# A change to a kernel

A Trainium2 kernel in raw Bass. Each change is traced through the code before it is run; then its result is given, and at the end why.

## The inputs

From the reference program:

~~~python
kernel_name = 'mk_prb_d1_jaxref_r4_b26716'
_drawn_inputs = setup_inputs
def setup_inputs(seed: int=0):
    np.random.seed(seed)
    _w = jnp.asarray
    def _L0_attn_setup():
        import jax, jax.numpy as jnp
        import numpy as np
        import math
        D_MODEL = 512
        NUM_HEADS = 16
        HEAD_DIM = D_MODEL // NUM_HEADS
        key = jax.random.key(seed)
        k_x, k_wqkv, k_bqkv, k_wo, k_bo = jax.random.split(key, 5)
        B, S = (2, 512)
        scale = 1.0 / math.sqrt(D_MODEL)
        return {'x': jax.random.normal(k_x, (B, S, D_MODEL), dtype=jnp.float32), 'w_qkv': jax.random.normal(k_wqkv, (3 * D_MODEL, D_MODEL), dtype=jnp.float32) * scale, 'b_qkv': jax.random.normal(k_bqkv, (3 * D_MODEL,), dtype=jnp.float32) * 0.01, 'w_out': jax.random.normal(k_wo, (D_MODEL, D_MODEL), dtype=jnp.float32) * scale, 'b_out': jax.random.normal(k_bo, (D_MODEL,), dtype=jnp.float32) * 0.01}
    _L0_attn_in = _L0_attn_setup()
    def _L0_ffn_setup():
        import jax, jax.numpy as jnp
        import numpy as np
        HIDDEN = 512
        INTER = 1408
        B, S = (2, 512)
        def _ternary(key, shape):
            return jax.random.randint(key, shape, -1, 2).astype(jnp.float32)
        key = jax.random.key(seed)
        ks = jax.random.split(key, 7)
        x = jax.random.normal(ks[0], (B, S, HIDDEN), dtype=jnp.float32)
        gate_w = _ternary(ks[1], (INTER, HIDDEN))
        up_w = _ternary(ks[2], (INTER, HIDDEN))
        down_w = _ternary(ks[3], (HIDDEN, INTER))
        gate_s = jax.random.uniform(ks[4], (INTER,), minval=0.01, maxval=0.1, dtype=jnp.float32)
        up_s = jax.random.uniform(ks[5], (INTER,), minval=0.01, maxval=0.1, dtype=jnp.float32)
        down_s = jax.random.uniform(ks[6], (HIDDEN,), minval=0.01, maxval=0.1, dtype=jnp.float32)
        return {'x': x, 'gate_w': gate_w, 'up_w': up_w, 'down_w': down_w, 'gate_s': gate_s, 'up_s': up_s, 'down_s': down_s}
    _L0_ffn_in = _L0_ffn_setup()
    _d = {'L0_attn_x': _L0_attn_in['x'], 'L0_attn_w_qkv': _L0_attn_in['w_qkv'], 'L0_attn_b_qkv': _L0_attn_in['b_qkv'], 'L0_attn_w_out': _L0_attn_in['w_out'], 'L0_attn_b_out': _L0_attn_in['b_out'], 'L0_ffn_gate_w': _L0_ffn_in['gate_w'], 'L0_ffn_up_w': _L0_ffn_in['up_w'], 'L0_ffn_down_w': _L0_ffn_in['down_w'], 'L0_ffn_gate_s': _L0_ffn_in['gate_s'], 'L0_ffn_up_s': _L0_ffn_in['up_s'], 'L0_ffn_down_s': _L0_ffn_in['down_s']}
    _x0 = _d['L0_attn_x']
    _d['L0_attn_x'] = jax.random.normal(jax.random.fold_in(jax.random.key(seed), 1), (16, 512, 512), dtype=_x0.dtype)
    del _x0
    return _d
def setup_inputs(seed=0):
    import zlib
    import numpy as np
    out = dict(_drawn_inputs(seed))
    spreads = {}
    factors = {'L0_attn_b_qkv': 8.0, 'L0_attn_b_out': 8.0}
    for name, (base, spread) in spreads.items():
        noise = np.random.default_rng([zlib.crc32(name.encode()), seed]).standard_normal(out[name].shape)
        drawn = base * np.exp(spread * noise) if base else spread * noise
        out[name] = jnp.asarray(drawn.astype(out[name].dtype))
    for name, factor in factors.items():
        out[name] = (out[name] * factor).astype(out[name].dtype)
    return out
~~~

## The kernel

This version passes the check below. Parts that the changes do not touch are left out, as marked.

~~~python
from contextlib import ExitStack
import math
import concourse.bass as bass
from concourse import mybir
F32 = mybir.dt.float32
F16 = mybir.dt.float16
I32 = mybir.dt.int32
ALU = mybir.AluOpType
ACT = mybir.ActivationFunctionType
AX = mybir.AxisListType.X
ABSMAX = bass.bass_isa.ReduceOp.absmax
P = 128
B, S, D = 16, 512, 512
H, HD = 16, 32
FF = 1408
EPS = 1e-5
DC = D // P
TT = S // P
NT = FF // P
QK = 2 * D // P
E3 = 3 * D
HG = P // HD
KQ = 3 * HD
MROWS = 2
KS_ROWS = KQ + MROWS
MSCALE = 1024.0
BIGHALF = 32768.0
OW = 66
HSHIFT = 2.0 ** -7
# ... lines 30 to 36 stand in the diff
    qk_hi=QK, v_hi=TT, max_stored=H, exp_done=H, p_hi=H, o_lo_part=H, tanh_done=NT, h_hi=NT,
    attn_t_done=DC, x_t_done=DC,
    qk_lo=QK, v_biased=TT, v_lo=TT, block_max=4 * H, max_hi=H, max_lo=H, gated=NT, hidden=NT, h_lo=NT,
    o_recip=H, o_sum=H, o_norm=H, o_hi=H, o_lo=H,
# ... lines 41 to 60 stand in the diff
            return ctx.enter_context(nc.sbuf_tensor(name, shape, dt))
        weights = sb("weights", [P, 2 * (DC * (E3 + D + 2 * FF) + NT * D)], F16)
# ... lines 63 to 69 stand in the diff
        ident = sb("ident", [P, P], F16)
        big_ident = sb("big_ident", [P, P], F16)
        future = sb("future", [P, P], F16)
        bqk = sb("bqk", [P, QK])
        gs = sb("gs", [P, NT])
        us = sb("us", [P, NT])
        tanh_scale = sb("tanh_scale", [P, NT])
        h_scale = sb("h_scale", [P, NT])
# ... lines 78 to 81 left out
        cst = sb("cst", [P, 8])
# ... lines 83 to 89 left out
        minus_max = sb("minus_max", [P, TT])
        max_hl = sb("max_hl", [P, TT, 2], F16)
        o_lo_sb = sb("o_lo_sb", [P, TT, HD])
        o_tmp = sb("o_tmp", [P, TT, HD])
        l_recip = sb("l_recip", [P, TT])
        ps = ctx.enter_context(nc.psum_tensor("ps", [P, 8, 512], F32))
        ps_flat = ps[:, :, :].rearrange("p b n -> p (b n)")
# ... lines 97 to 99 left out
        o_ht = o_p + n_p
        o_oh = o_ht + n_h
        def area(offset, n):
            return arena[:, offset:offset + n]
        ks = area(o_ks, n_stack).rearrange("p (s n) -> p s n", s=H)
        qs = area(o_qs, n_stack).rearrange("p (s n) -> p s n", s=H)
        vv = area(o_vv, n_v).rearrange("p (k h w) -> p k h w", k=TT, h=H)
        p32 = [area(o_p + 2 * PW * i, 2 * PW).bitcast(F32) for i in range(2)]
        p32_blocks = [area(o_p + 2 * PW * i, 2 * 3 * 512).bitcast(F32)
                      .rearrange("p (a n) -> p a n", a=3)[:, :, 0:P] for i in range(2)]
# ... lines 110 to 116 stand in the diff
        res = area(o_vv, 2 * TT * D).bitcast(F32).rearrange("p (t n) -> p t n", t=TT)
        x_in = area(o_p, 2 * TT * D).bitcast(F32).rearrange("p (t n) -> p t n", t=TT)
        x_hl = area(o_p + 2 * TT * D, 2 * TT * D).rearrange("p (w t n) -> p w t n", w=2, t=TT)
        sizes = [DC * E3, DC * D, DC * FF, DC * FF, NT * D]
# ... lines 121 to 124 left out
        wqkv, wout, wgate, wup, wdown = [[wview(i, w, c) for w in range(2)]
                                         for i, c in enumerate([DC, DC, DC, DC, NT])]
# ... lines 127 to 130 left out
        sem = {n: ctx.enter_context(nc.semaphore(n)) for n in PER}
        weights_loaded = [ctx.enter_context(nc.semaphore(f"weights_loaded{i}")) for i in range(5)]
        smalls_loaded = ctx.enter_context(nc.semaphore("smalls_loaded"))
        matrix_max = ctx.enter_context(nc.semaphore("matrix_max"))
        max_reduced = ctx.enter_context(nc.semaphore("max_reduced"))
        scales_done = ctx.enter_context(nc.semaphore("scales_done"))
        w_hi_done = ctx.enter_context(nc.semaphore("w_hi_done"))
        w_lo_done = ctx.enter_context(nc.semaphore("w_lo_done"))
        lo_found = ctx.enter_context(nc.semaphore("lo_found"))
        flags_done = ctx.enter_context(nc.semaphore("flags_done"))
        consts_done = ctx.enter_context(nc.semaphore("consts_done"))
        wait_over = {e: ctx.enter_context(nc.semaphore(f"wait_over_{e}")) for e in ("dve", "pool")}
        block = ctx.enter_context(nc.Block())
        PREP = [0, 2, 3, 1, 4]
        N_SCALES = 3
        N_SCALES_ALL = 14
        N_CONSTS = 8
        @block.sync
        def _(sp):
# ... lines 150 to 156 left out
            ]):
                sp.dma_start(dst, src, allow_slow_non_contiguous=True).then_inc(smalls_loaded, 16)
            for i in PREP:
                if i == 4:
                    sp.wait_ge(w_lo_done, 1)
                sp.dma_start(staged[i].rearrange("p (c n) -> p c n", c=chunks[i]),
                             sources[i].rearrange("(c p) n -> p c n", p=P)).then_inc(weights_loaded[i], 16)
# ... lines 164 to 176 stand in the diff
                for t in range(TT):
                    sp.dma_start(res[:, t, :], x[b].rearrange("(t p) n -> p t n", p=P)[:, t, :])\
                      .then_inc(sem["res_loaded"], 16)
                for t in range(TT):
                    sp.wait_ge(sem["out_added"], at(b, "out_added", t + 1))
                    sp.dma_start(out[b].rearrange("(t p) n -> p t n", p=P)[:, t, :], res[:, t, :])\
                      .then_inc(sem["out_stored"], 16)
# ... lines 184 to 187 left out
            sp.wait_ge(sem["out_stored"], B * PER["out_stored"])
        @block.tensor
        def _(pe):
            def mm(o, l, r, start, stop):
                return nc.tensor.matmul(o, lhsT=l, rhs=r, start=start, stop=stop, skip_group_check=True)
# ... lines 193 to 209 left out
            gu_has_lo = pe.value_load(lo_flag[0:1, 0:1].bitcast(I32))
            down_has_lo = pe.value_load(lo_flag[0:1, 1:2].bitcast(I32))
            def three(o, wts, rhs_of, wsl, n):
                for k, (a, v) in enumerate([(0, 0), (1, 0), (0, 1)]):
# ... lines 214 to 250 stand in the diff
                    for n, (qts) in enumerate([(3,), (0, 2), (1,)]):
                        if n == 2 and s > 0:
                            pe.wait_ge(sem["exp_done"], at(b, "exp_done", s))
                        for qt in qts:
                            bank, col = AOFF[qt]
                            w = (qt + 1) * P
                            mm(ps[:, bank, col:col + w], qs[0:KQ, s, qt * P:(qt + 1) * P],
                               ks[0:KQ, s, 0:w], True, False)
                            last = mm(ps[:, bank, col + w - P:col + w], big_ident[:, :], future[:, :], False, True)
                        last.then_inc(sem["max_scores_ready"], 1)
                def max_rows(s):
                    pe.wait_ge(sem["max_lo"], at(b, "max_lo", s + 1))
                    for qt in range(TT):
                        last = mm(ps[0:MROWS, 3, qt * P:(qt + 1) * P], max_hl[:, qt, :], ident[:, :], True, True)
                    last.then_inc(sem["max_rows_ready"], 1)
                def scores(s):
                    pe.wait_ge(sem["max_stored"], at(b, "max_stored", s + 1))
                    for kt in (0, 1, 3, 2):
                        w = S - kt * P
                        last = mm(ps_flat[:, POFF[kt]:POFF[kt] + w], ks[0:KS_ROWS, s, kt * P:(kt + 1) * P],
# ... lines 271 to 277 stand in the diff
                    else:
                        pe.wait_ge(sem["o_sum"], at(b, "o_sum", s))
                    pe.wait_ge(sem["p_lo"], at(b, "p_lo", s + 1))
                    for qt in range(TT):
                        for kt in range(qt + 1):
                            cols = slice(POFF[kt] + (qt - kt) * P, POFF[kt] + (qt - kt + 1) * P)
                            mm(ps[:, 5, qt * OW:(qt + 1) * OW], ph[s % 2][:, cols], vv[:, kt, h, :], kt == 0, False)
# ... lines 285 to 328 stand in the diff
                    pe.wait_ge(sem["hidden"], at(b, "hidden", NT))
                    for c in range(DC):
                        for w in range(2):
                            for t in range(TT):
                                last = nc.tensor.transpose(
# ... lines 334 to 336 left out
                def project(t):
                    pe.wait_ge(sem["ffn_scaled"], at(b, "ffn_scaled", t + 1))
                    if t == 0:
                        pe.wait_ge(sem["attn_t_done"], at(b, "attn_t_done", DC))
                    toks = slice(t * P, (t + 1) * P)
                    for k, (a, v) in enumerate([(0, 0), (1, 0), (0, 1)]):
                        for c in range(DC):
# ... lines 344 to 353 stand in the diff
                if not last_row:
                    turn_x(b + 1)
                project(2)
# ... lines 357 to 362 left out
        def _(act):
# ... lines 364 to 370 left out
            def keep_x(b, first):
                if not first:
                    act.wait_ge(sem["up_ready"], at(b - 1, "up_ready", NT))
                for c in range(DC):
                    act.wait_ge(sem["x_turned"], at(b, "x_turned", c + 1))
                    nc.scalar.copy(x_t[:, c, :, :].rearrange("p w n -> p (w n)"),
# ... lines 377 to 432 stand in the diff
                        act.wait_ge(sem["scores_ready"], at(b, "scores_ready", H))
                    nc.scalar.copy(o_t[:, c, :, :].rearrange("p w n -> p (w n)"),
                                   ps[:, 4 + c, :].bitcast(F16)).then_inc(sem["attn_t_done"], 1)
                if not last_row:
# ... lines 437 to 442 left out
        def _(dve):
# ... lines 444 to 507 left out
                dve.wait_ge(sem["x_loaded"], at(b, "x_loaded", 16))
# ... lines 509 to 515 left out
            def normalise(b, t):
                dve.wait_ge(sem["ln_rstd"], at(b, "ln_rstd", 1))
                v.tensor_scalar(x_in[:, t, :], x_in[:, t, :], moments[:, t, 0:1], rstd[:, t:t + 1],
                                ALU.subtract, ALU.mult).then_inc(sem["ln_norm"], 1)
                dve.wait_ge(sem["ln_norm"], at(b, "ln_norm", t + 1))
                v.tensor_copy(x_hl[:, 0, t, :], x_in[:, t, :]).then_inc(sem["ln_hi"], 1)
                dve.wait_ge(sem["ln_hi"], at(b, "ln_hi", t + 1))
                v.tensor_tensor(x_hl[:, 1, t, :], x_in[:, t, :], x_hl[:, 0, t, :], ALU.subtract)\
                    .then_inc(sem["ln_lo"], 1)
            layernorm(0, True)
# ... lines 526 to 593 stand in the diff
                                           in1=ffn_out[:, t, :], op0=ALU.mult, op1=ALU.add)\
                        .then_inc(sem["both_added"], 1)
                    dve.wait_ge(sem["both_added"], at(b, "both_added", t + 1))
                    dve.wait_ge(sem["x_plus_bias"], at(b, "x_plus_bias", t + 1))
# ... lines 598 to 614 stand in the diff
                    combine(t)
            row(0, False)
            with dve.Fori(1, B - 1) as b:
# ... lines 618 to 620 left out
        def _(pool):
# ... lines 622 to 649 left out
                    pool.wait_ge(sem["out_stored"], at(b - 1, "out_stored", 16 * TT))
                edge = vv[:, :, :, HD:HD + 2].rearrange("p k h w -> p (k h) w")
                pool.wait_ge(sem["x_t_done"], at(b, "x_t_done", DC)).then_inc(wait_over["pool"], 1)
# ... lines 653 to 658 left out
                    g.tensor_tensor(pl[s % 2], p32[s % 2], ph[s % 2], ALU.subtract).then_inc(sem["p_lo"], 1)
# ... lines 660 to 663 left out
                        pool.wait_ge(sem["exp_done"], at(b, "exp_done", s + 1)).then_inc(wait_over["pool"], 1)
# ... lines 665 to 673 left out
                    pool.wait_ge(sem["res_loaded"], at(b, "res_loaded", 16 * TT))
# ... lines 675 to 679 left out
            row(B - 1, True)
def kernel(L0_attn_x, L0_attn_w_qkv, L0_attn_b_qkv, L0_attn_w_out, L0_attn_b_out, L0_ffn_gate_w, L0_ffn_up_w,
           L0_ffn_down_w, L0_ffn_gate_s, L0_ffn_up_s, L0_ffn_down_s):
# ... lines 683 to 689 stand in the diff
        "gate_t": np.asarray(L0_ffn_gate_w).T, "up_t": np.asarray(L0_ffn_up_w).T,
        "down_t": np.asarray(L0_ffn_down_w).T,
# ... lines 692 to 699 left out
~~~

## The check

Each version is built for the chip and then run in the instruction-level simulator with its race detector on. The run must end, and the outputs must be finite and agree with the reference within bounds. A version can fail by a data race, a semaphore race, a deadlock, NaN or inf, wrong values, a read of memory that it has not written, or a refusal by the build. The simulator fills memory that was never written with NaN and refuses most reads of bytes that still belong to an earlier tile.

## Change 1, to the kernel above

~~~diff
--- before.py
+++ after.py
@@ -30,7 +30,30 @@
 PW = 1280
 POFF = [0, 512, 1024, 896]
 AOFF = [(4, 0), (2, 256), (4, 128), (3, 0)]
-N_STACK_DMA = 12
+PARTS = dict(v=3, q=3, k=3, g=2, u=2)
+QK_BEFORE = {1: 1, 3: 2, 5: 3}
+ITEMS = [("v", 2), ("v", 3)]
+for f in range(NT):
+    if f in QK_BEFORE:
+        ITEMS += [("q", QK_BEFORE[f]), ("k", QK_BEFORE[f])]
+    ITEMS += [("g", f), ("u", f)]
+STEPS = range(-1, H + 1)
+PLACES = {-1: (3, 3, 2)} | {s: (2, 1, 1) for s in range(H - 1)}
+def lay_out():
+    parts = [(n, k) for n, (kind, _) in enumerate(ITEMS) for k in range(PARTS[kind])]
+    placed, ends = {}, {}
+    for step, counts in PLACES.items():
+        for place, count in enumerate(counts):
+            placed[step, place], parts = parts[:count], parts[count:]
+            for n, k in placed[step, place]:
+                if k == PARTS[ITEMS[n][0]] - 1:
+                    ends.setdefault((step, place), []).append(n)
+    assert not parts
+    return placed, ends
+PLACED, ENDS = lay_out()
+def qk_count(kind, t):
+    return 2 * t + (kind == "k") + 1
+STACK_DMAS = 6
 PER = dict(
     qk_ready=QK, v_ready=TT, max_scores_ready=3 * H, max_rows_ready=H, scores_ready=H, pv_ready=H,
     gate_ready=NT, up_ready=NT, down_ready=TT, proj_ready=TT, attn_turned=DC, x_turned=DC,
@@ -41,20 +64,14 @@
     ffn_scaled=TT, both_added=TT, out_added=TT,
     ln_stats=TT, ln_moments=TT, ln_vareps=1, ln_norm=TT, ln_hi=TT, ln_lo=TT, ln_rstd=1,
     masked=H, p_lo=H, ones_set=1, x_plus_bias=TT,
-    q_stacked=16 * N_STACK_DMA, k_stacked=16 * N_STACK_DMA, x_loaded=16, res_loaded=16 * TT,
+    stacked0=16 * STACK_DMAS * DC, stacked1=16 * STACK_DMAS * DC, stacked2=16 * STACK_DMAS * DC,
+    stacked3=16 * STACK_DMAS * DC, x_loaded=16, res_loaded=16 * TT,
     out_stored=16 * TT,
 )
 LN_SEMS = {"ln_stats", "ln_moments", "ln_vareps", "ln_norm", "ln_hi", "ln_lo", "ln_rstd", "x_loaded",
            "x_turned", "x_t_done"}
 def at(b, name, n):
     return b * PER[name] + n
-def gate_step(f):
-    return -1 + (f * H) // NT
-STEPS = range(-1, H + 1)
-GATE_AT = {gate_step(f): f for f in range(NT)}
-UP_AT = {gate_step(f) + 1: f for f in range(NT)}
-def head_of(slot):
-    return (slot % DC) * HG + slot // DC
 def block_program(nc, x, w_qkv_t, b_qkv, w_out_t, b_out, gate_t, up_t, down_t, gate_s, up_s, down_s, out):
     with ExitStack() as ctx:
         def sb(name, shape, dt=F32):
@@ -63,7 +80,8 @@
         x_t = sb("x_t", [P, DC, 2, S], F16)
         n_stack, n_v, n_p, n_h, n_o = H * S, TT * H * OW, 8 * PW, 2 * NT * S, 2 * TT * D
         arena = sb("arena", [P, 2 * n_stack + n_v + n_p + n_h + n_o], F16)
-        hidden_tmp = sb("hidden_tmp", [P, S])
+        stage = sb("stage", [P, 2, 2, 2, S], F16)
+        hidden_tmp = sb("hidden_tmp", [P, 2, S])
         bout_bc = sb("bout_bc", [P, D])
         downs_bc = sb("downs_bc", [P, D])
         bv_bc = sb("bv_bc", [P, D])
@@ -110,7 +128,6 @@
         ph = [area(o_p + 4 * PW + PW * i, PW) for i in range(2)]
         pl = [area(o_p + 6 * PW + PW * i, PW) for i in range(2)]
         h_t = area(o_ht, n_h).rearrange("p (w i n) -> p w i n", w=2, i=NT)
-        stage = area(o_ht, 4 * DC * S).rearrange("p (s w t n) -> p s w t n", s=2, w=2, t=DC)
         o_hl = area(o_oh, n_o).rearrange("p (w t n) -> p w t n", w=2, t=TT)
         o_t = area(o_qs, 2 * DC * S).rearrange("p (c w n) -> p c w n", c=DC, w=2)
         ffn_out = area(o_qs + 2 * DC * S, 2 * TT * D).bitcast(F32).rearrange("p (t n) -> p t n", t=TT)
@@ -164,13 +181,19 @@
             sp.wait_ge(w_lo_done, 5)
             sp.dma_start(x_in, x[0].rearrange("(t p) n -> p t n", p=P)).then_inc(sem["x_loaded"], 16)
             def row(b, last):
-                for side, (dst, name) in enumerate([(qs, "q_stacked"), (ks, "k_stacked")]):
-                    sp.wait_ge(sem["qk_lo"], at(b, "qk_lo", DC * (side + 1)))
+                for t in range(DC):
                     for j in range(HG):
-                        for g in range(3):
-                            part = [(0, 0, 1), (0, 1, 0)][side][g]
-                            sp.dma_start(dst[g * HD:(g + 1) * HD, j * DC:(j + 1) * DC, :],
-                                         stage[j * HD:(j + 1) * HD, side, part, :, :]).then_inc(sem[name], 16)
+                        name = f"stacked{j}"
+                        if t:
+                            sp.wait_ge(sem[name], at(b, name, 16 * STACK_DMAS * t))
+                        for side, dst in enumerate([qs, ks]):
+                            if j == 0:
+                                sp.wait_ge(sem["qk_lo"], at(b, "qk_lo", 2 * t + side + 1))
+                            for g in range(3):
+                                part = [(0, 0, 1), (0, 1, 0)][side][g]
+                                sp.dma_start(dst[g * HD:(g + 1) * HD, t * HG + j, :],
+                                             stage[j * HD:(j + 1) * HD, t % 2, side, part, :])\
+                                  .then_inc(sem[name], 16)
                 sp.wait_ge(sem["pv_ready"], at(b, "pv_ready", H))
                 if not last:
                     sp.dma_start(x_in, x[b + 1].rearrange("(t p) n -> p t n", p=P)).then_inc(sem["x_loaded"], 16)
@@ -214,37 +237,74 @@
                     for c in range(n):
                         last = mm(o, wts[a][:, c, wsl], rhs_of(v, c), k == 0 and c == 0, k == 2 and c == n - 1)
                 return last
-            def ffn_in(o, wts, i):
-                cols = slice(i * P, (i + 1) * P)
-                for c in range(DC):
-                    mm(o, wts[0][:, c, cols], x_t[:, c, 0, :], c == 0, False)
-                with pe.If(gu_has_lo != 0):
+            def row(b, first, last_row):
+                def qk_part(bank, kind, t, k):
+                    a, v = [(0, 0), (1, 0), (0, 1)][k]
+                    col = (t + (DC if kind == "k" else 0)) * P
                     for c in range(DC):
-                        mm(o, wts[1][:, c, cols], x_t[:, c, 0, :], False, False)
-                for c in range(DC):
-                    last = mm(o, wts[0][:, c, cols], x_t[:, c, 1, :], False, c == DC - 1)
-                return last
-            def row(b, first, last_row):
-                for n in range(QK):
-                    if n == 0:
-                        pe.wait_ge(sem["x_t_done"], at(b, "x_t_done", DC))
-                    if n < 4 and not first:
+                        last = mm(ps[:, bank, :], wqkv[a][:, c, col:col + P], x_t[:, c, v, :],
+                                  k == 0 and c == 0, k == 2 and c == DC - 1)
+                    if k == 2:
+                        last.then_inc(sem["qk_ready"], 1)
+                def v_part(bank, t, k):
+                    a, v = [(0, 0), (1, 0), (0, 1)][k]
+                    for c in range(DC):
+                        last = mm(ps[:, bank, :], x_t[:, c, v, t * P:(t + 1) * P], wqkv[a][:, c, 2 * D:E3],
+                                  k == 0 and c == 0, k == 2 and c == DC - 1)
+                    if k == 2:
+                        last.then_inc(sem["v_ready"], 1)
+                def ffn_part(bank, wts, f, k, name):
+                    cols = slice(f * P, (f + 1) * P)
+                    for c in range(DC):
+                        last = mm(ps[:, bank, :], wts[0][:, c, cols], x_t[:, c, k, :], k == 0 and c == 0,
+                                  k == 1 and c == DC - 1)
+                    if k == 1:
+                        last.then_inc(sem[name], 1)
+                    else:
+                        with pe.If(gu_has_lo != 0):
+                            for c in range(DC):
+                                mm(ps[:, bank, :], wts[1][:, c, cols], x_t[:, c, 0, :], False, False)
+                def bank_read(n):
+                    if n < 2:
+                        return
+                    kind, i = ITEMS[n - 2]
+                    if kind == "v":
+                        pe.wait_ge(sem["v_biased"], at(b, "v_biased", i + 1))
+                    elif kind == "g":
+                        pe.wait_ge(sem["gated"], at(b, "gated", i + 1))
+                    elif kind == "u":
+                        pe.wait_ge(sem["hidden"], at(b, "hidden", i + 1))
+                    else:
+                        pe.wait_ge(sem["qk_lo"], at(b, "qk_lo", qk_count(kind, i)))
+                def fill(step, place):
+                    for n, k in PLACED.get((step, place), []):
+                        kind, i = ITEMS[n]
+                        bank = 6 + n % 2
+                        if k == 0:
+                            bank_read(n)
+                        if kind == "v":
+                            v_part(bank, i, k)
+                        elif kind in "qk":
+                            qk_part(bank, kind, i, k)
+                        elif kind == "g":
+                            ffn_part(bank, wgate, i, k, "gate_ready")
+                        else:
+                            ffn_part(bank, wup, i, k, "up_ready")
+                pe.wait_ge(sem["x_t_done"], at(b, "x_t_done", DC))
+                for n, kind in enumerate("qk"):
+                    if not first:
                         pe.wait_ge(sem["both_added"], at(b - 1, "both_added", n + 1))
-                    if n >= 4:
-                        pe.wait_ge(sem["qk_lo"], at(b, "qk_lo", n - 3))
-                    three(ps[:, n % 4, :], wqkv, lambda v, c: x_t[:, c, v, :], slice(n * P, (n + 1) * P), DC)\
-                        .then_inc(sem["qk_ready"], 1)
-                for t in range(TT):
-                    for k, (a, v) in enumerate([(0, 0), (1, 0), (0, 1)]):
-                        for c in range(DC):
-                            last = mm(ps[:, 4 + t, :], x_t[:, c, v, t * P:(t + 1) * P],
-                                      wqkv[a][:, c, 2 * D:E3], k == 0 and c == 0, k == 2 and c == DC - 1)
-                    last.then_inc(sem["v_ready"], 1)
+                    for k in range(3):
+                        qk_part(n, kind, 0, k)
+                for t in range(2):
+                    for k in range(3):
+                        v_part(4 + t, t, k)
                 def scores_for_max(s):
+                    name = f"stacked{s % HG}"
+                    pe.wait_ge(sem[name], at(b, name, 16 * STACK_DMAS * (s // HG + 1)))
                     if s == 0:
-                        pe.wait_ge(sem["q_stacked"], at(b, "q_stacked", 16 * N_STACK_DMA))
-                        pe.wait_ge(sem["k_stacked"], at(b, "k_stacked", 16 * N_STACK_DMA))
-                        pe.wait_ge(sem["qk_lo"], at(b, "qk_lo", QK))
+                        if not first:
+                            pe.wait_ge(sem["both_added"], at(b - 1, "both_added", 4))
                         pe.wait_ge(sem["v_biased"], at(b, "v_biased", 1))
                     else:
                         pe.wait_ge(sem["max_stored"], at(b, "max_stored", s))
@@ -271,7 +331,7 @@
                                   qs[0:KS_ROWS, s, kt * P:S], True, True)
                     last.then_inc(sem["scores_ready"], 1)
                 def values(s):
-                    h = head_of(s)
+                    h = s
                     if s == 0:
                         pe.wait_ge(sem["v_lo"], at(b, "v_lo", TT))
                         pe.wait_ge(sem["ones_set"], at(b, "ones_set", 1))
@@ -285,44 +345,33 @@
                             last = mm(ps[:, 5, qt * OW:qt * OW + HD + 2], pl[s % 2][:, cols],
                                       vv[:, kt, h, 0:HD + 2], False, kt == qt)
                     last.then_inc(sem["pv_ready"], 1)
-                for step in STEPS:
+                for step in STEPS[:-2]:
                     nxt, val = step + 1, step - 1
-                    if nxt < H:
-                        scores_for_max(nxt)
-                    if step in UP_AT:
-                        f = UP_AT[step]
-                        if f == 0:
-                            pe.wait_ge(sem["v_biased"], at(b, "v_biased", TT))
-                        else:
-                            pe.wait_ge(sem["hidden"], at(b, "hidden", f))
-                        ffn_in(ps[:, 7, :], wup, f).then_inc(sem["up_ready"], 1)
-                    if nxt < H:
-                        max_rows(nxt)
+                    scores_for_max(nxt)
+                    fill(step, 0)
+                    max_rows(nxt)
+                    fill(step, 1)
+                    scores(nxt)
                     if 0 <= val:
                         values(val)
-                    if nxt < H:
-                        scores(nxt)
-                    if step in GATE_AT:
-                        f = GATE_AT[step]
-                        if f == 0:
-                            pe.wait_ge(sem["v_biased"], at(b, "v_biased", TT))
-                        else:
-                            pe.wait_ge(sem["gated"], at(b, "gated", f))
-                        ffn_in(ps[:, 6, :], wgate, f).then_inc(sem["gate_ready"], 1)
+                    fill(step, 2)
                 def down(t):
                     if t == 0:
-                        pe.wait_ge(sem["h_hi"], at(b, "h_hi", NT))
-                        pe.wait_ge(sem["h_lo"], at(b, "h_lo", NT))
+                        pe.wait_ge(sem["h_lo"], at(b, "h_lo", NT - 1))
                         pe.wait_ge(sem["exp_done"], at(b, "exp_done", H))
                         pe.wait_ge(sem["max_stored"], at(b, "max_stored", H))
                     toks = slice(t * P, (t + 1) * P)
-                    for i in range(NT):
-                        mm(ps[:, t, :], h_t[:, 0, i, toks], wdown[0][:, i, :], i == 0, False)
-                    with pe.If(down_has_lo != 0):
-                        for i in range(NT):
-                            mm(ps[:, t, :], h_t[:, 0, i, toks], wdown[1][:, i, :], False, False)
-                    for i in range(NT):
-                        last = mm(ps[:, t, :], h_t[:, 1, i, toks], wdown[0][:, i, :], False, i == NT - 1)
+                    groups = [range(NT - 1), range(NT - 1, NT)] if t == 0 else [range(NT)]
+                    for tiles in groups:
+                        if NT - 1 in tiles:
+                            pe.wait_ge(sem["h_lo"], at(b, "h_lo", NT))
+                        for i in tiles:
+                            mm(ps[:, t, :], h_t[:, 0, i, toks], wdown[0][:, i, :], i == 0, False)
+                        with pe.If(down_has_lo != 0):
+                            for i in tiles:
+                                mm(ps[:, t, :], h_t[:, 0, i, toks], wdown[1][:, i, :], False, False)
+                        for i in tiles:
+                            last = mm(ps[:, t, :], h_t[:, 1, i, toks], wdown[0][:, i, :], False, i == NT - 1)
                     last.then_inc(sem["down_ready"], 1)
                 def turn_attention():
                     pe.wait_ge(sem["o_lo"], at(b, "o_lo", H))
@@ -344,10 +393,12 @@
                             last = mm(ps[:, t, :], o_t[:, c, v, toks], wout[a][:, c, :],
                                       k == 0 and c == 0, k == 2 and c == DC - 1)
                     last.then_inc(sem["proj_ready"], 1)
+                values(H - 2)
                 down(0)
+                values(H - 1)
                 down(1)
+                down(2)
                 turn_attention()
-                down(2)
                 down(3)
                 project(0)
                 project(1)
@@ -377,56 +428,75 @@
                                    ps[:, 4 + c, :].bitcast(F16)).then_inc(sem["x_t_done"], 1)
             keep_x(0, True)
             def row(b, last_row):
-                for n in range(QK):
-                    act.wait_ge(sem["qk_ready"], at(b, "qk_ready", n + 1))
-                    nc.scalar.activation(stage[:, n // DC, 0, n % DC, :], ps[:, n % 4, :], ACT.Identity,
-                                         bias=bqk[:, n:n + 1]).then_inc(sem["qk_hi"], 1)
-                if not (isinstance(b, int) and b == 0):
-                    act.wait_ge(sem["out_stored"], at(b - 1, "out_stored", 16 * TT))
-                for t in range(TT):
+                def qk_hi(bank, kind, t):
+                    n = qk_count(kind, t)
+                    act.wait_ge(sem["qk_ready"], at(b, "qk_ready", n))
+                    tile = t + (DC if kind == "k" else 0)
+                    nc.scalar.activation(stage[:, t % 2, int(kind == "k"), 0, :], ps[:, bank, :], ACT.Identity,
+                                         bias=bqk[:, tile:tile + 1]).then_inc(sem["qk_hi"], 1)
+                def v_hi(t):
                     act.wait_ge(sem["v_biased"], at(b, "v_biased", t + 1))
-                    nc.scalar.copy(vv[:, t, :, 0:HD], hidden_tmp[:, :].rearrange("p (h d) -> p h d", h=H))\
+                    if t == 0 and not (isinstance(b, int) and b == 0):
+                        act.wait_ge(sem["out_stored"], at(b - 1, "out_stored", 16 * TT))
+                    nc.scalar.copy(vv[:, t, :, 0:HD], hidden_tmp[:, t % 2, :].rearrange("p (h d) -> p h d", h=H))\
                         .then_inc(sem["v_hi"], 1)
+                def tanh(bank, f):
+                    act.wait_ge(sem["gate_ready"], at(b, "gate_ready", f + 1))
+                    if f < 2:
+                        act.wait_ge(sem["v_lo"], at(b, "v_lo", TT))
+                    else:
+                        act.wait_ge(sem["h_lo"], at(b, "h_lo", f - 1))
+                    nc.scalar.activation(hidden_tmp[:, f % 2, :], ps[:, bank, :], ACT.Tanh,
+                                         scale=tanh_scale[:, f:f + 1]).then_inc(sem["tanh_done"], 1)
+                def h_hi(f):
+                    act.wait_ge(sem["hidden"], at(b, "hidden", f + 1))
+                    nc.scalar.copy(h_t[:, 0, f, :], hidden_tmp[:, f % 2, :]).then_inc(sem["h_hi"], 1)
+                def first_read(step, place):
+                    for n in ENDS.get((step, place), []):
+                        kind, i = ITEMS[n]
+                        if kind in "qk":
+                            qk_hi(6 + n % 2, kind, i)
+                        elif kind == "g":
+                            tanh(6 + n % 2, i)
+                def second_read(step, place):
+                    for n in ENDS.get((step, place), []):
+                        kind, i = ITEMS[n]
+                        if kind == "v":
+                            v_hi(i)
+                        elif kind == "u":
+                            h_hi(i)
+                qk_hi(0, "q", 0)
+                qk_hi(1, "k", 0)
+                v_hi(0)
+                v_hi(1)
                 for step in STEPS:
                     nxt, val = step + 1, step - 1
+                    first_read(step - 1, 2)
                     if 0 <= step < H:
                         act.wait_ge(sem["masked"], at(b, "masked", step + 1))
                         if step >= 2:
                             act.wait_ge(sem["pv_ready"], at(b, "pv_ready", step - 1))
                         nc.scalar.copy(ph[step % 2], p32[step % 2]).then_inc(sem["p_hi"], 1)
-                    if step - 1 in GATE_AT:
-                        f = GATE_AT[step - 1]
-                        act.wait_ge(sem["gate_ready"], at(b, "gate_ready", f + 1))
-                        if f == 0:
-                            act.wait_ge(sem["v_lo"], at(b, "v_lo", TT))
-                        else:
-                            act.wait_ge(sem["h_lo"], at(b, "h_lo", f))
-                        nc.scalar.activation(hidden_tmp[:, :], ps[:, 6, :], ACT.Tanh,
-                                             scale=tanh_scale[:, f:f + 1]).then_inc(sem["tanh_done"], 1)
+                    first_read(step, 0)
+                    second_read(step - 1, 2)
                     if nxt < H:
                         act.wait_ge(sem["max_rows_ready"], at(b, "max_rows_ready", nxt + 1))
                         nc.scalar.copy(qs[KQ:KS_ROWS, nxt, :], ps[0:MROWS, 3, :]).then_inc(sem["max_stored"], 1)
+                    second_read(step, 0)
+                    first_read(step, 1)
+                    if nxt < H:
+                        act.wait_ge(sem["scores_ready"], at(b, "scores_ready", nxt + 1))
+                        if nxt >= 2:
+                            act.wait_ge(sem["p_lo"], at(b, "p_lo", nxt - 1))
+                        nc.scalar.activation(p32[nxt % 2], ps_flat[:, 0:PW], ACT.Exp,
+                                             scale=cst[:, 0:1]).then_inc(sem["exp_done"], 1)
                     if 0 <= val:
                         act.wait_ge(sem["pv_ready"], at(b, "pv_ready", val + 1))
                         if val:
                             act.wait_ge(sem["o_sum"], at(b, "o_sum", val))
                         nc.scalar.copy(o_lo_sb[:, :, :], ps[:, 5, 0:TT * OW].rearrange(
                             "p (t w) -> p t w", t=TT)[:, :, HD + 2:OW]).then_inc(sem["o_lo_part"], 1)
-                    if nxt < H:
-                        act.wait_ge(sem["scores_ready"], at(b, "scores_ready", nxt + 1))
-                        if nxt >= 2:
-                            act.wait_ge(sem["p_lo"], at(b, "p_lo", nxt - 1))
-                        elif not (isinstance(b, int) and b == 0) or nxt == 0:
-                            act.wait_ge(sem["x_t_done"], at(b, "x_t_done", DC))
-                        nc.scalar.activation(p32[nxt % 2], ps_flat[:, 0:PW], ACT.Exp,
-                                             scale=cst[:, 0:1]).then_inc(sem["exp_done"], 1)
-                    if step in UP_AT:
-                        f = UP_AT[step]
-                        act.wait_ge(sem["hidden"], at(b, "hidden", f + 1))
-                        if f == 0:
-                            act.wait_ge(sem["k_stacked"], at(b, "k_stacked", 16 * N_STACK_DMA))
-                            act.wait_ge(sem["q_stacked"], at(b, "q_stacked", 16 * N_STACK_DMA))
-                        nc.scalar.copy(h_t[:, 0, f, :], hidden_tmp[:, :]).then_inc(sem["h_hi"], 1)
+                    second_read(step, 1)
                 for c in range(DC):
                     act.wait_ge(sem["attn_turned"], at(b, "attn_turned", c + 1))
                     if c == 0:
@@ -526,68 +596,110 @@
             for t in range(TT):
                 normalise(0, t)
             def row(b, last_row):
-                for n in range(QK):
-                    dve.wait_ge(sem["qk_hi"], at(b, "qk_hi", n + 1))
-                    v.scalar_tensor_tensor(out=stage[:, n // DC, 1, n % DC, :], in0=ps[:, n % 4, :],
-                                           scalar=bqk[:, n:n + 1], in1=stage[:, n // DC, 0, n % DC, :],
+                def qk_lo(bank, kind, t):
+                    n = qk_count(kind, t)
+                    dve.wait_ge(sem["qk_hi"], at(b, "qk_hi", n))
+                    tile = t + (DC if kind == "k" else 0)
+                    v.scalar_tensor_tensor(out=stage[:, t % 2, int(kind == "k"), 1, :], in0=ps[:, bank, :],
+                                           scalar=bqk[:, tile:tile + 1],
+                                           in1=stage[:, t % 2, int(kind == "k"), 0, :],
                                            op0=ALU.add, op1=ALU.subtract).then_inc(sem["qk_lo"], 1)
-                for t in range(TT):
+                def v_bias(bank, t):
                     dve.wait_ge(sem["v_ready"], at(b, "v_ready", t + 1))
-                    if t:
-                        dve.wait_ge(sem["v_lo"], at(b, "v_lo", t))
-                    v.tensor_tensor(hidden_tmp[:, :], ps[:, 4 + t, :], bv_bc[:, :], ALU.add)\
+                    if t >= 2:
+                        dve.wait_ge(sem["v_lo"], at(b, "v_lo", t - 1))
+                    v.tensor_tensor(hidden_tmp[:, t % 2, :], ps[:, bank, :], bv_bc[:, :], ALU.add)\
                         .then_inc(sem["v_biased"], 1)
+                def v_lo(t):
                     dve.wait_ge(sem["v_hi"], at(b, "v_hi", t + 1))
-                    v.tensor_tensor(vv[:, t, :, HD + 2:OW], hidden_tmp[:, :].rearrange("p (h d) -> p h d", h=H),
+                    v.tensor_tensor(vv[:, t, :, HD + 2:OW],
+                                    hidden_tmp[:, t % 2, :].rearrange("p (h d) -> p h d", h=H),
                                     vv[:, t, :, 0:HD], ALU.subtract).then_inc(sem["v_lo"], 1)
-                for step in STEPS:
+                def gated(bank, f):
+                    dve.wait_ge(sem["tanh_done"], at(b, "tanh_done", f + 1))
+                    v.scalar_tensor_tensor(out=hidden_tmp[:, f % 2, :], in0=hidden_tmp[:, f % 2, :], scalar=1.0,
+                                           in1=ps[:, bank, :], op0=ALU.add, op1=ALU.mult).then_inc(sem["gated"], 1)
+                def hidden(bank, f):
+                    dve.wait_ge(sem["gated"], at(b, "gated", f + 1))
+                    dve.wait_ge(sem["up_ready"], at(b, "up_ready", f + 1))
+                    v.scalar_tensor_tensor(out=hidden_tmp[:, f % 2, :], in0=hidden_tmp[:, f % 2, :],
+                                           scalar=h_scale[:, f:f + 1], in1=ps[:, bank, :], op0=ALU.mult,
+                                           op1=ALU.mult).then_inc(sem["hidden"], 1)
+                def h_lo(f):
+                    dve.wait_ge(sem["h_hi"], at(b, "h_hi", f + 1))
+                    v.tensor_tensor(h_t[:, 1, f, :], hidden_tmp[:, f % 2, :], h_t[:, 0, f, :], ALU.subtract)\
+                        .then_inc(sem["h_lo"], 1)
+                def first_read(step, place):
+                    for n in ENDS.get((step, place), []):
+                        kind, i = ITEMS[n]
+                        bank = 6 + n % 2
+                        if kind == "v":
+                            v_bias(bank, i)
+                        elif kind in "qk":
+                            qk_lo(bank, kind, i)
+                        elif kind == "g":
+                            gated(bank, i)
+                        else:
+                            hidden(bank, i)
+                def second_read(step, place):
+                    for n in ENDS.get((step, place), []):
+                        kind, i = ITEMS[n]
+                        if kind == "v":
+                            v_lo(i)
+                        elif kind == "u":
+                            h_lo(i)
+                def row_max(s):
+                    for n, qts in enumerate([(3,), (0, 2), (1,)]):
+                        dve.wait_ge(sem["max_scores_ready"], at(b, "max_scores_ready", 3 * s + n + 1))
+                        for qt in qts:
+                            bank, col = AOFF[qt]
+                            v.tensor_reduce(minus_max[:, qt:qt + 1], ps[:, bank, col:col + (qt + 1) * P], AX,
+                                            ALU.max, negate=True).then_inc(sem["block_max"], 1)
+                    dve.wait_ge(sem["block_max"], at(b, "block_max", 4 * s + 4))
+                    v.tensor_scalar(max_hl[:, :, 0], minus_max[:, :], 1.0 / MSCALE, None, ALU.mult)\
+                        .then_inc(sem["max_hi"], 1)
+                    dve.wait_ge(sem["max_hi"], at(b, "max_hi", s + 1))
+                    v.scalar_tensor_tensor(out=max_hl[:, :, 1], in0=minus_max[:, :], scalar=1.0 / MSCALE,
+                                           in1=max_hl[:, :, 0], op0=ALU.mult, op1=ALU.subtract)\
+                        .then_inc(sem["max_lo"], 1)
+                def attention_out(h):
+                    o_ps = ps[:, 5, 0:TT * OW].rearrange("p (t w) -> p t w", t=TT)
+                    cols = slice(h * HD, (h + 1) * HD)
+                    dve.wait_ge(sem["o_lo_part"], at(b, "o_lo_part", h + 1))
+                    v.reciprocal(l_recip[:, :], o_ps[:, :, HD]).then_inc(sem["o_recip"], 1)
+                    v.tensor_tensor(o_tmp[:, :, :], o_ps[:, :, 0:HD], o_lo_sb[:, :, :], ALU.add)\
+                        .then_inc(sem["o_sum"], 1)
+                    dve.wait_ge(sem["o_sum"], at(b, "o_sum", h + 1))
+                    v.tensor_tensor(o_tmp[:, :, :], o_tmp[:, :, :],
+                                    l_recip[:, :].unsqueeze(2).to_broadcast([P, TT, HD]), ALU.mult)\
+                        .then_inc(sem["o_norm"], 1)
+                    dve.wait_ge(sem["o_norm"], at(b, "o_norm", h + 1))
+                    v.tensor_copy(o_hl[:, 0, :, cols], o_tmp[:, :, :]).then_inc(sem["o_hi"], 1)
+                    dve.wait_ge(sem["o_hi"], at(b, "o_hi", h + 1))
+                    v.tensor_tensor(o_hl[:, 1, :, cols], o_tmp[:, :, :], o_hl[:, 0, :, cols], ALU.subtract)\
+                        .then_inc(sem["o_lo"], 1)
+                    dve.wait_ge(sem["o_lo"], at(b, "o_lo", h + 1))
+                qk_lo(0, "q", 0)
+                qk_lo(1, "k", 0)
+                for t in range(2):
+                    v_bias(4 + t, t)
+                for t in range(2):
+                    v_lo(t)
+                for step in STEPS[:-2]:
                     nxt, val = step + 1, step - 1
-                    if nxt < H:
-                        for n, qts in enumerate([(3,), (0, 2), (1,)]):
-                            dve.wait_ge(sem["max_scores_ready"], at(b, "max_scores_ready", 3 * nxt + n + 1))
-                            for qt in qts:
-                                bank, col = AOFF[qt]
-                                v.tensor_reduce(minus_max[:, qt:qt + 1], ps[:, bank, col:col + (qt + 1) * P], AX,
-                                                ALU.max, negate=True).then_inc(sem["block_max"], 1)
-                        dve.wait_ge(sem["block_max"], at(b, "block_max", 4 * nxt + 4))
-                        v.tensor_scalar(max_hl[:, :, 0], minus_max[:, :], 1.0 / MSCALE, None, ALU.mult)\
-                            .then_inc(sem["max_hi"], 1)
-                        dve.wait_ge(sem["max_hi"], at(b, "max_hi", nxt + 1))
-                        v.scalar_tensor_tensor(out=max_hl[:, :, 1], in0=minus_max[:, :], scalar=1.0 / MSCALE,
-                                               in1=max_hl[:, :, 0], op0=ALU.mult, op1=ALU.subtract)\
-                            .then_inc(sem["max_lo"], 1)
-                    if step in UP_AT:
-                        f = UP_AT[step]
-                        dve.wait_ge(sem["tanh_done"], at(b, "tanh_done", f + 1))
-                        v.scalar_tensor_tensor(out=hidden_tmp[:, :], in0=hidden_tmp[:, :], scalar=1.0,
-                                               in1=ps[:, 6, :], op0=ALU.add, op1=ALU.mult).then_inc(sem["gated"], 1)
-                        dve.wait_ge(sem["gated"], at(b, "gated", f + 1))
-                        dve.wait_ge(sem["up_ready"], at(b, "up_ready", f + 1))
-                        v.scalar_tensor_tensor(out=hidden_tmp[:, :], in0=hidden_tmp[:, :],
-                                               scalar=h_scale[:, f:f + 1], in1=ps[:, 7, :], op0=ALU.mult,
-                                               op1=ALU.mult).then_inc(sem["hidden"], 1)
+                    first_read(step - 1, 2)
+                    second_read(step - 1, 1)
+                    row_max(nxt)
+                    first_read(step, 0)
+                    second_read(step - 1, 2)
+                    first_read(step, 1)
+                    second_read(step, 0)
                     if 0 <= val:
-                        h = head_of(val)
-                        o_ps = ps[:, 5, 0:TT * OW].rearrange("p (t w) -> p t w", t=TT)
-                        cols = slice(h * HD, (h + 1) * HD)
-                        dve.wait_ge(sem["o_lo_part"], at(b, "o_lo_part", val + 1))
-                        v.reciprocal(l_recip[:, :], o_ps[:, :, HD]).then_inc(sem["o_recip"], 1)
-                        v.tensor_tensor(o_tmp[:, :, :], o_ps[:, :, 0:HD], o_lo_sb[:, :, :], ALU.add)\
-                            .then_inc(sem["o_sum"], 1)
-                        dve.wait_ge(sem["o_sum"], at(b, "o_sum", val + 1))
-                        v.tensor_tensor(o_tmp[:, :, :], o_tmp[:, :, :],
-                                        l_recip[:, :].unsqueeze(2).to_broadcast([P, TT, HD]), ALU.mult)\
-                            .then_inc(sem["o_norm"], 1)
-                        dve.wait_ge(sem["o_norm"], at(b, "o_norm", val + 1))
-                        v.tensor_copy(o_hl[:, 0, :, cols], o_tmp[:, :, :]).then_inc(sem["o_hi"], 1)
-                        dve.wait_ge(sem["o_hi"], at(b, "o_hi", val + 1))
-                        v.tensor_tensor(o_hl[:, 1, :, cols], o_tmp[:, :, :], o_hl[:, 0, :, cols], ALU.subtract)\
-                            .then_inc(sem["o_lo"], 1)
-                        dve.wait_ge(sem["o_lo"], at(b, "o_lo", val + 1))
-                    if step in UP_AT:
-                        dve.wait_ge(sem["h_hi"], at(b, "h_hi", f + 1))
-                        v.tensor_tensor(h_t[:, 1, f, :], hidden_tmp[:, :], h_t[:, 0, f, :], ALU.subtract)\
-                            .then_inc(sem["h_lo"], 1)
+                        attention_out(val)
+                first_read(H - 2, 2)
+                second_read(H - 2, 1)
+                second_read(H - 2, 2)
+                attention_out(H - 2)
                 def combine(t):
                     dve.wait_ge(sem["proj_ready"], at(b, "proj_ready", t + 1))
                     v.scalar_tensor_tensor(out=ffn_out[:, t, :], in0=ps[:, t, :], scalar=cst[:, 1:2],
@@ -598,17 +710,19 @@
                     v.tensor_tensor(res[:, t, :], res[:, t, :], ffn_out[:, t, :], ALU.add)\
                         .then_inc(sem["out_added"], 1)
                 for t in range(TT):
+                    if t == 3 and not last_row:
+                        for i in range(TT):
+                            normalise(b + 1, i)
                     dve.wait_ge(sem["down_ready"], at(b, "down_ready", t + 1))
                     if t == 0:
                         dve.wait_ge(sem["scores_ready"], at(b, "scores_ready", H))
                     v.scalar_tensor_tensor(out=ffn_out[:, t, :], in0=ps[:, t, :], scalar=cst[:, 2:3],
                                            in1=downs_bc[:, :], op0=ALU.mult, op1=ALU.mult)\
                         .then_inc(sem["ffn_scaled"], 1)
-                    if t == 1 and not last_row:
+                    if t == 0:
+                        attention_out(H - 1)
+                    if t == 2 and not last_row:
                         layernorm(b + 1, False)
-                if not last_row:
-                    for t in range(TT):
-                        normalise(b + 1, t)
                 for t in range(TT):
                     if t == 0:
                         dve.wait_ge(sem["ffn_scaled"], at(b, "ffn_scaled", TT))
@@ -683,7 +797,7 @@
     import numpy as np
     import concourse.bacc as bacc
     from concourse.bass_utils import run_bass_kernel_spmd
-    nc = bacc.Bacc("TRN2", target_bir_lowering=False, num_devices=1)
+    nc = bacc.Bacc("TRN2", target_bir_lowering=False, num_devices=1, dynamic_dma_scratch_size=2048)
     arrays = {
         "x": L0_attn_x, "w_qkv_t": np.asarray(L0_attn_w_qkv).T, "b_qkv": L0_attn_b_qkv,
         "w_out_t": np.asarray(L0_attn_w_out).T, "b_out": L0_attn_b_out,
~~~

### Trace

1. The hunks in order.
 - Tables: ITEMS, PLACES, `lay_out`, STACK_DMAS = 6. PLACES is built with `{-1: (3, 3, 2)} | {s: (2, 1, 1) ...}`.
 - PER: q_stacked/k_stacked become stacked0..3, each 16*6*4 = 384 per row. `head_of` goes.
 - SBUF: `stage` becomes its own [P,2,2,2,512] F16 tensor and leaves the arena; `hidden_tmp` gets two slots.
 - SP: stacking DMAs per (t, j), head slot t*4+j.
 - PE: q/k/v/gate/up parts are spread over the steps in banks 6 and 7; `down`, `values` and `turn_attention` are reordered.
 - ACT and DVE: matching reorders, and `normalise` moves.
 - Builder: `dynamic_dma_scratch_size=2048`.

2. Table count. NT = 1408//128 = 11. ITEMS holds 2 v, 6 q/k and 22 g/u, so 30 items. Parts: 6 + 18 + 44 = 68. PLACES: 8 + 15*4 = 68. `assert not parts` holds. Items alternate banks: v2 is n=0 (bank 6), v3 n=1 (7), g0 n=2 (6), u0 n=3 (7), q1 n=4, k1 n=5, g1 n=6. Every pair starts even, so q and g use bank 6, k and u bank 7.

3. Placement. Step -1: place 0 is v2 k0-2, place 1 is v3, place 2 is g0 both parts. Step 0: place 0 u0 both; place 1 q1 k0; place 2 q1 k1. Step 1: place 0 q1 k2 and k1 k0; place 1 k1 k1; place 2 k1 k2. Four parts per step follow: step 2 g1,u1; step 3 g2,u2; step 4 q2 k0-1 | k2 | k2's k0; step 5 k2's k1,k2 | g3 k0 | g3 k1; step 6 u3 | g4; step 7 u4 | q3 k0 | k1; step 8 q3 k2, k3 k0 | k3 k1 | k3 k2; steps 9-14 g5,u5 to g10,u10. Step 14 ends with u10 k1 at place 2.

4. Are tiles stacked in time? Head 4 is needed by `scores_for_max(4)` at step 3, and tile 1 ends at step 1 place 2. Head 8 is needed at step 7, and tile 2 ends at step 5 place 0. Head 12 is needed at step 11, and tile 3 ends at step 8. No cycle there.

5. Stage slot reuse. Tile 2 writes stage slot 0, read by tile 0's DMAs. ACT's `qk_hi` for q2 waits only `qk_ready`. Is that ordered behind `stacked0..3` ≥ 96? The q2 part runs on PE at step 4, after `scores_for_max(4)` and (5), which wait stacked0 and stacked1 ≥ 192; `scores_for_max(3)` earlier waited stacked3 ≥ 96. All four tile-0 groups were waited by PE before q2, and `qk_ready` carries that order. Tile 3 on slot 1 runs at steps 7-8: PE waited heads 4 to 7 at steps 3-6, closing tile 1. For the next row, tile 0 and tile 1 reuse slots whose tile 2 and 3 DMAs (heads 8-15) PE waited on. Closed by the PE waits.

6. Do the stacked waits have ambiguous increments? Within one j, SP waits 96*t before issuing the next six, so at 96(t+1) all six of this tile and all before are complete. The next row's t=0 has no SP wait for the previous row's 384. SP waits `pv_ready` H, which follows PE's wait for head 12+j at 384. So it is ordered.

7. Queue and write hazards in qs/ks across rows. `o_t` and `ffn_out` alias qs. Row b+1's tile-0 DMAs write qs slots 0-3. o_t covers 2*4*512 = 4096 elements, slots 0-7; ffn_out covers 4096 more, slots 8-15. Tile 0 in row b+1 follows `qk_lo`, following PE's project in row b, so slots 0-7 are free. Tile 2 (slots 8-11) is written at step 4+ of row b+1, and ffn_out is last read by DVE's out-added, which precedes DVE's row b+1 `qk_lo` in order. `scores_for_max(0)` and `v_hi` wait further; `v_hi` 0 waits `out_stored`, whose chain follows `out_added`. Tile 2's `qk_lo` is long after `v_lo`, so it is covered.
 Within row b: o_t is written after ACT's waits, but `ffn_out` t=0 is written at `down_ready` 1, with `scores_ready` H. PE's matmul of scores(15) is the last reader of qs, so DVE is ordered. The qs rows KQ.. by ACT are before that too.

8. PE order at the tail. STEPS[:-2] is -1..14. Step 14: scores(15), values(13), fill. Then values(14), down(0), values(15), down(1), down(2), turn_attention, down(3). down(0) writes bank 0 after `exp_done` H and `max_stored` H. ACT at step 14: exp 15, o_lo_part 13, second_read(14,1); step 15: first_read(14,2) is empty of q/g, since u10 is no first read on ACT; `masked` 16, `p_hi`, then second_read(14,2) = h_hi(10). DVE after the loop: first_read(14,2) = hidden(10), second reads, attention_out(14), then waits `down_ready` 1. down(0) needs `h_lo` 10, then 11. h_lo(10) needs h_hi(10), whose ACT position needs `masked` 16 and `pv_ready` 14 (`step-1`). Fine. attention_out(14) needs o_lo_part 15, which needs pv_ready 15 from values(14), before down(0). values(14) needs `o_sum` 14 (head 13), given by DVE at step 14. values(15) needs o_sum 15, given by attention_out(14). down(1), down(2) write banks 1 and 2; bank 3 holds max scores and rows, finished. Fine.

9. DVE: `ffn_scaled` 1, then attention_out(15), down 1 and 2 scaled, then layernorm(b+1), then `normalise` before `down_ready` 4. layernorm needs x_loaded, which SP issues after `pv_ready` H: values(15) is before down(1). x_in aliases the arena at o_p, 4096 elements, over p32 (0 to 5120); x_hl spans 4096 to 8192, over p32[1], ph and part of pl. normalise writes x_hl after pv_ready 16. Pool and ACT readers of p32 are ordered by p_lo. Then turn_attention waits `o_lo` H, present. turn_x(b+1) waits on ln. PE down(3) does not depend on DVE's `normalise`; no cycle.

10. Bank use by `turn_attention`: ps 4..7. It follows down(2) now. Banks 4/5: bank 5 is read by attention_out(15), and `o_lo` H covers it. Banks 6/7 are read by gated(10) and hidden(10), covered by `h_lo`. Banks 6/7 of row b+1: v2 at n<2 has no `bank_read`, but the previous readers are ACT `keep_x` copies, covered by `x_t_done`. Bank 4, 5 for v0 and v1 likewise. Row scores for max(0) need banks 2, 3, 4: `both_added` 4 and `v_biased` 1 are waited. values(0) waits `v_lo` TT, so bank 5 is closed.

11. values(0) runs at step 1 and needs v_lo(3). DVE v3 ends at (-1,1): v_bias in first_read(-1,1); v_lo is second_read(step-1,1) at step 0. ACT v_hi(3) is second_read(-1,1) at the end of step -1. v_lo(3) precedes row_max(1). tanh(0) on ACT in step 0 `first_read(-1,2)` waits `v_lo` 4: DVE in step 0 does first_read(-1,2) = gated(0) FIRST, waiting `tanh_done` 1, and only then second_read(-1,1) = v_lo(3).

12. The printed order settles that: in DVE's loop at step 0, `first_read(step - 1, 2)` precedes `second_read(step - 1, 1)`. ENDS[(-1,2)] must be checked: place 2 holds two parts, g0 k=0 and k=1, and PARTS g = 2, so g0 ends there.13. The counts for row 0: `v_lo(0)` and `v_lo(1)` run before the loop (2). At step -1, second_read(-1,0) gives v_lo(2) (3). The fourth increment is v_lo(3), in second_read(-1,1), called only at step 0. ACT's tanh(0), `if f < 2`, waits `at(0, "v_lo", TT)` = 4. It is the only source of `tanh_done` 1. DVE's gated(0) waits `tanh_done` ≥ 1, with v_lo(3) behind it on the same in-order stream. DVE and ACT wait on each other.

14. Could another path raise either? `v_lo` is incremented only in DVE's `v_lo(t)` in the printed row code, and `tanh_done` only in `tanh`. PE's v3 and g0 do not matter: `gate_ready` can arrive, but the second ACT wait stays at 3 of 4. PE later stops for `max_lo` 2, since row_max(1) also lies behind gated(0). An earlier stop is not visible: step -1 needs ACT max_stored 1, exp_done 1 and v_hi(3), all reachable, since v_bias(3) waits only `v_lo` 2.

15. Other candidates: SBUF growth is 8 KiB stage plus 2 KiB hidden_tmp per partition, with the scratch reduced to 2048; the total cannot be formed from printed lines. No operand is newly illegal in the steps above. The circular wait is met in row 0 on every schedule, because each engine's queue order is fixed. The forecast is a hang at step 0 of the first row.

Verdict before the run: it deadlocks (chance of passing: 4 in 100).

### Result

The version deadlocked.

~~~text
DeadlockException: Deadlock detected!
simulate(): machine quiescent with 54 timeline(s) still parked — deadlock:
  core 0 I-5171: parked on SemWait { wait: SyncWait { sync_type: semaphore, id: 124, ant_name: Some("v_lo"), wait_mode: sem_ge_imm, wait_value: Some(4), wait_reg: None }, receive_overhead_ns: 8 }
  core 0 I-6202: parked on SemWait { wait: SyncWait { sync_type: semaphore, id: 118, ant_name: Some("tanh_done"), wait_mode: sem_ge_imm, wait_value: Some(1), wait_reg: None }, receive_overhead_ns: 7 }
[cut]
~~~

## Trying a fix

Steps 11 to 13 hold. I-5171 parked on `v_lo` 4 is ACT's `tanh(0)`; I-6202 parked on `tanh_done` 1 is DVE's `gated(0)`, queued ahead of `v_lo(3)`. The message is cut after these two. DVE must issue `v_lo(3)` first, keeping the wait that protects `hidden_tmp`.

~~~diff
--- before.py
+++ after.py
@@ -688,6 +688,6 @@
                 for step in STEPS[:-2]:
                     nxt, val = step + 1, step - 1
+                    second_read(step - 1, 1)
                     first_read(step - 1, 2)
-                    second_read(step - 1, 1)
                     row_max(nxt)
                     first_read(step, 0)
~~~

`v_lo(3)` needs only `v_hi` 4, which ACT gives at the end of step -1, before `tanh(0)`. Then `tanh_done` 1 and `gated(0)` follow. No u item ends at place 1, so the swap moves nothing else, and the tail's `second_read(H - 2, 1)` is empty. Counts and space stay the same. The later steps and the row handover trace without a cycle, but a race in an aliased area or in left-out Pool lines could still show. Chance of passing: 82 in 100.

The patched version passed the check.

The run confirms that issuing `v_lo(3)` before `gated(0)` breaks the cycle, and in the simulator no second fault followed; the patched version was not run on a chip. The patch cures the fault. It gives up nothing that could have run, since with ACT's wait for `TT` `gated(0)` can never start ahead of `v_lo(3)`. ACT's unchanged wait for `TT` is one more than `tanh(0)` needs for slot 0. The tail prints the same order, harmlessly, since `ENDS[(14, 1)]` is empty.

## Why change 1 failed

A wait can be met only by increments that their producer reaches without first needing something that the waiter gives only after that wait. Before the change, DVE issued all four `v_lo` before its step loop, so the same ACT wait was harmless.

The rule comes from the code and from the Trainium skill's PSUM page, which calls the ScalarE and VectorE queues strict FIFO. Its hang guide lists unsatisfiable waits as a cause of hangs, so a chip would hang too (not run).

The trace in hindsight. The forecast was right, and by the real cause. Steps 11, 12 and 13 decided it, and they hold. The failing run settled the cycle, but it stopped before it could test the tail order and the cross-row reuse of steps 5 to 10. The patched version ran through them and passed, which agrees with those steps. Step 9's "turn_x(b+1) waits on ln" still rests on left-out lines.

To carry over. When a change spreads work over pipeline steps and splits one buffer into slots, recount each old "all done" wait against what the producing engine's stream has issued before it blocks on the waiter. Either issue the counted work ahead of that block, or wait only for the reader of the slot that is overwritten.
